# A change to a kernel

A Trainium2 kernel in raw Bass. Each change is traced through the code before it is run; then its result is given, and at the end why.

## The inputs

From the reference program:

~~~python
kernel_name = 'mk_conv_preact_d2_conv_nchw1024_r2_dc38d5'
_drawn_inputs = setup_inputs
def setup_inputs(seed: int=0):
    np.random.seed(seed)
    _w = jnp.asarray
    def _rec_inputs():
        import jax
        import jax.numpy as jnp
        _gk = jax.random.key(seed)
        x = -0.000125 + 0.9999 * jax.random.normal(jax.random.fold_in(_gk, 1), (8, 512, 32, 32), jnp.float32)
        return x
    x = _rec_inputs()
    def _L0_conv_setup():
        import jax, jax.numpy as jnp
        import numpy as np
        CS = 5
        PAD = CS // 2
        EPS = 1e-12
        key = jax.random.key(seed)
        k1, k2, k3 = jax.random.split(key, 3)
        B, C, H, W = (8, 512, 32, 32)
        OC, INC = (512, C + CS * CS)
        feature = jax.random.normal(k1, (B, C, H, W), dtype=jnp.float32)
        conv_w = jax.random.normal(k2, (OC, INC), dtype=jnp.float32) * 0.02
        conv_b = jax.random.normal(k3, (OC,), dtype=jnp.float32) * 0.02
        return {'feature': feature, 'conv_w': conv_w, 'conv_b': conv_b}
    _L0_conv_all = _L0_conv_setup()
    _L0_conv_in = {k: v for k, v in _L0_conv_all.items() if k in ('conv_w', 'conv_b')}
    del _L0_conv_all
    def _L1_conv_setup():
        import jax, jax.numpy as jnp
        import numpy as np
        K = 5
        PAD = K // 2
        EPS = 1e-12
        key = jax.random.key(seed)
        k1, k2, k3 = jax.random.split(key, 3)
        b, c, h, w = (8, 512, 32, 32)
        out_ch = 512
        feature = jax.random.normal(k1, (b, c, h, w), dtype=jnp.float32)
        conv_w = jax.random.normal(k2, (out_ch, c + K * K), dtype=jnp.float32) * 0.02
        conv_b = jax.random.normal(k3, (out_ch,), dtype=jnp.float32) * 0.02
        return {'feature': feature, 'conv_w': conv_w, 'conv_b': conv_b}
    _L1_conv_all = _L1_conv_setup()
    _L1_conv_in = {k: v for k, v in _L1_conv_all.items() if k in ('conv_w', 'conv_b')}
    del _L1_conv_all
    return {'x': x, 'L0_conv_conv_w': _L0_conv_in['conv_w'], 'L0_conv_conv_b': _L0_conv_in['conv_b'], 'L1_conv_conv_w': _L1_conv_in['conv_w'], 'L1_conv_conv_b': _L1_conv_in['conv_b']}
def setup_inputs(seed=0):
    import zlib
    import numpy as np
    out = dict(_drawn_inputs(seed))
    spreads = {}
    factors = {'L0_conv_conv_b': 4.569, 'L1_conv_conv_b': 4.788}
    for name, (base, spread) in spreads.items():
        noise = np.random.default_rng([zlib.crc32(name.encode()), seed]).standard_normal(out[name].shape)
        drawn = base * np.exp(spread * noise) if base else spread * noise
        out[name] = jnp.asarray(drawn.astype(out[name].dtype))
    for name, factor in factors.items():
        out[name] = (out[name] * factor).astype(out[name].dtype)
    return out
~~~

## The kernel

This version passes the check below.

~~~python
from contextlib import ExitStack
import concourse.bass as bass
from concourse import mybir
ALU = mybir.AluOpType
ACT = mybir.ActivationFunctionType
AX = mybir.AxisListType
F32 = mybir.dt.float32
F16 = mybir.dt.float16
I32 = mybir.dt.int32
P = 128
HALF = 512
BATCHES, LAYERS = 8, 2
UNITS = BATCHES * LAYERS
LEAD = 2
RING = 4
V_SCALE = 256.0
W_SCALE = 1024.0
def unit_layer(u):
    if u <= LEAD:
        return 0
    return 1 if u % 2 or u > UNITS - LEAD - 2 else 0
def unit_batch(u):
    if u <= LEAD:
        return u
    if unit_layer(u) == 0:
        return (u + LEAD) // 2
    return (u - LEAD - 1) // 2 if u < UNITS - LEAD else u - BATCHES
ORDER = [(unit_layer(u), unit_batch(u)) for u in range(UNITS)]
assert sorted(ORDER) == [(l, b) for l in range(LAYERS) for b in range(BATCHES)]
FIRST_LOOPED, PERIOD, TRIPS = 3, 4, 2
LAST_LOOPED = FIRST_LOOPED + PERIOD * TRIPS - 1
for _k in range(FIRST_LOOPED - 1, FIRST_LOOPED + PERIOD + 1):
    for _i in range(TRIPS):
        assert unit_layer(_k + PERIOD * _i) == unit_layer(_k)
        assert unit_batch(_k + PERIOD * _i) == unit_batch(_k) + _i * PERIOD // 2
def build(nc, x, w0, b0, w1, b1, out):
    B, C, HI, WI = x.shape
    PIX = HI * WI
    KT = C // P
    CI = w0.shape[1]
    S = 5
    R = S // 2
    NS = S * S
    GROUP = C // 32
    ROWS = P // WI
    BLOCKS = PIX // P
    BAND = (ROWS + 2 * R) * WI
    PAIRS = BLOCKS // 2
    REACH = 2 * R * WI + S
    CENTRE = R * WI + R
    SPAN = HALF // WI
    PW = WI + 2 * R
    PSZ = PW * (HI + 2 * R)
    BACK = 64
    NROWS = BACK + NS + 1
    MIR = (HI - 1) * PW + WI
    GPAD = 64
    GSZ = GPAD + BLOCKS * P * BAND + GPAD
    GROUPS = 2 * KT
    BN = 6
    assert (B, UNITS) == (BATCHES, B * LAYERS) and BAND * 2 == HALF
    weights = (w0, w1)
    biases = (b0, b1)
    x_v = x.rearrange("b (t p) h w -> b p t (h w)", p=P)
    out_v = out.rearrange("b (t p) h w -> b p t (h w)", p=P)
    ctx = ExitStack()
    with ctx:
        def sb(name, shape, dt):
            return ctx.enter_context(nc.sbuf_tensor(name, shape, dt))
        def ps(name, shape, dt):
            return ctx.enter_context(nc.psum_tensor(name, shape, dt))
        def sem(name):
            return ctx.enter_context(nc.semaphore(name))
        band_dram = nc.dram_tensor("band_dram", (2, GSZ), F32)
        rows_dram = nc.dram_tensor("rows_dram", (2, (NS + 1) * PSZ), F32)
        xs = sb("xs", [P, RING, KT, PIX], F32)
        opnd = sb("opnd", [P, RING, 2, KT, PIX], F16)
        wh = sb("wh", [P, LAYERS, KT, C], F16)
        whh = sb("whh", [P, LAYERS, KT, C], F16)
        wl = sb("wl", [P, LAYERS, KT, C], F16)
        wvol = sb("wvol", [P, LAYERS, C], F16)
        vol = sb("vol", [P, PIX], F16)
        v2 = sb("v2", [P, 2, PIX], F32)
        band = sb("band", [P, PAIRS, HALF], F32)
        skew = sb("skew", [P, BLOCKS, REACH], F32)
        nbr = sb("nbr", [P, BLOCKS, NROWS], F32)
        rows = sb("rows", [NROWS, PSZ], F32)
        mirror = sb("mirror", [NS, HI * PW], F32)
        rn_far = sb("rn_far", [NS, HI * PW], F32)
        rn_own = sb("rn_own", [NS, HI * PW], F32)
        corr = sb("corr", [NS, PIX], F32)
        act_out = sb("act_out", [P, 2, HALF], F32)
        ident = sb("ident", [P, P], F32)
        avg = sb("avg", [P, P], F32)
        stats = sb("stats", [P, KT, 2, BN], F32)
        mv = sb("mv", [P, KT, 2], F32)
        gmv = sb("gmv", [P, KT, 2], F32)
        gvar = sb("gvar", [P, KT], F32)
        gstd = sb("gstd", [P, KT], F32)
        grs = sb("grs", [P, KT], F32)
        gtmp = sb("gtmp", [P, KT], F32)
        affine = sb("affine", [P, 2, 2, KT], F32)
        nsq = sb("nsq", [P, BLOCKS], F32)
        nrm = sb("nrm", [P, BLOCKS], F32)
        rn0 = sb("rn0", [P, BLOCKS], F32)
        rtmp = sb("rtmp", [P, BLOCKS], F32)
        rn = sb("rn", [P, BLOCKS], F32)
        carrier = sb("carrier", [P, 16], F32)
        wmax = sb("wmax", [P, LAYERS, KT], F32)
        wup = sb("wup", [P, LAYERS, KT], F32)
        wdown = sb("wdown", [P, LAYERS, KT], F32)
        bias = sb("bias", [P, LAYERS, KT], F32)
        w_raw = [opnd[:, RING - LAYERS + l, :, :, :].rearrange("p a t n -> p (a t n)").bitcast(F32)
                 [:, 0:KT * CI].rearrange("p (t n) -> p t n", t=KT) for l in range(LAYERS)]
        conv_ps = ps("conv_ps", [P, 4, HALF], F32)
        gram_ps = ps("gram_ps", [P, 2, HALF], F32)
        turn_ps = ps("turn_ps", [P, 2, HALF], F32)
        const_step = sem("const_step")
        pads_out = sem("pads_out")
        w_in = [sem(f"w_in{l}") for l in range(LAYERS)]
        x_in = [[sem(f"x_in{q}_{t}") for t in range(KT)] for q in range(2)]
        x_out = [sem(f"x_out{t}") for t in range(KT)]
        w_step = sem("w_step")
        w_turned = sem("w_turned")
        w_high = sem("w_high")
        w_half = sem("w_half")
        w_low = sem("w_low")
        bn_step = sem("bn_step")
        group_avg = sem("group_avg")
        gn_step = sem("gn_step")
        gn_root = sem("gn_root")
        high = sem("high")
        twice = sem("twice")
        low = sem("low")
        gram = sem("gram")
        band_sb = sem("band_sb")
        band_out = sem("band_out")
        skew_in = sem("skew_in")
        rn_step = sem("rn_step")
        rn_root = sem("rn_root")
        turned = sem("turned")
        rows_v = sem("rows_v")
        rows_a = sem("rows_a")
        rows_out = sem("rows_out")
        mirror_in = sem("mirror_in")
        corr_step = sem("corr_step")
        vol_high = sem("vol_high")
        vol_low = sem("vol_low")
        conv = sem("conv")
        relu = sem("relu")
        x_sum = sem("x_sum")
        CONSTS = 11
        BN_STEPS = KT + KT + 2
        GN_STEPS = 11
        RN_STEPS = 8
        CORR_STEPS = 3
        W_STEPS = 6
        W_HIGHS = KT + 2
        W_LOWS = KT + 1
        def wait(eng, s, value):
            if not isinstance(value, int) or value > 0:
                eng.wait_ge(s, value)
        def ring_slot(b):
            return b % RING
        def slots(eng, step):
            for k in range(-1, FIRST_LOOPED):
                step(k, k, 0)
            with eng.Fori(0, TRIPS) as i:
                for k0 in range(FIRST_LOOPED, FIRST_LOOPED + PERIOD):
                    step(k0 + PERIOD * i, k0, i)
            for k in range(LAST_LOOPED + 1, UNITS + 1):
                step(k, k, 0)
        def valid(u):
            return 0 <= u < UNITS
        def w_turned_at(l, n):
            return conv_ps[:, n, :] if l == 0 and n < KT else gram_ps[:, n % 2, :]
        NORM_AT = lambda k0: 6 if k0 == 0 else 2
        TURN_AT = lambda k0: 6 if k0 == 0 else 4
        HOLD = 1
        W_AT = 3
        block = ctx.enter_context(nc.Block())
        @block.sync
        def _(sp):
            def load(b, slot, q):
                for t in range(KT):
                    sp.dma_start(xs[:, slot, t, :], x_v[b, :, t, :]).then_inc(x_in[q][t], 16)
            def load_weights(l):
                sp.dma_start(w_raw[l], weights[l].rearrange("(t p) c -> p t c", p=P)).then_inc(w_in[l], 16)
                with nc.allow_non_contiguous_dma(reason="512 bias values, once"):
                    sp.dma_start(bias[:, l, :], biases[l].rearrange("(t p) -> p t", p=P)).then_inc(w_in[l], 16)
            load(0, 0, 0)
            load(1, 1, 1)
            for l in range(LAYERS):
                load_weights(l)
            sp.wait_ge(const_step, CONSTS)
            for q in range(2):
                sp.dma_start(band_dram[q:q + 1, 0:GPAD], rows[0:1, 0:GPAD]).then_inc(pads_out, 16)
                sp.dma_start(band_dram[q:q + 1, GSZ - GPAD:GSZ], rows[0:1, 0:GPAD]).then_inc(pads_out, 16)
            sp.wait_ge(pads_out, 64)
            sp.wait_ge(bn_step, BN_STEPS)
            load(2, 2, 0)
            def tile_out(k, k0, i, t):
                b = unit_batch(k0 - 1) + 2 * i
                sp.wait_ge(x_sum, GROUPS * (k - 1) + 2 * t + 2)
                sp.dma_start(out_v[b, :, t, :], xs[:, ring_slot(b), t, :]).then_inc(x_out[t], 16)
            def tile_in(k, k0, i, t):
                b_0 = unit_batch(k0 - 1)
                b = b_0 + 2 * i
                if b_0 + RING < BATCHES:
                    sp.wait_ge(x_out[t], 16 * (b + 1))
                    sp.dma_start(xs[:, ring_slot(b), t, :], x_v[b + RING, :, t, :]).then_inc(x_in[b_0 % 2][t], 16)
            def band_through_dram(k, q):
                for p in range(PAIRS):
                    sp.wait_ge(band_sb, PAIRS * k + p + 1)
                    dst = bass.AP(band_dram, q * GSZ + GPAD + 2 * p * P * BAND,
                                  [[BAND, P], [P * BAND, 2], [1, BAND]])
                    sp.dma_start(dst, band[:, p, :].rearrange("p (a n) -> p a n", a=2)).then_inc(band_out, 16)
                sp.wait_ge(band_out, 16 * PAIRS * (k + 1))
                src = bass.AP(band_dram, q * GSZ + GPAD - R, [[BAND + 1, P], [P * BAND, BLOCKS], [1, REACH]])
                sp.dma_start(skew[:, :, :], src).then_inc(skew_in, 16)
            def rows_to_dram(k, q):
                sp.wait_ge(rows_v, k + 1)
                sp.wait_ge(rows_a, k + 1)
                sp.dma_start(rows_dram[q:q + 1, :].rearrange("a (s n) -> (a s) n", s=NS + 1),
                             rows[BACK:NROWS, :]).then_inc(rows_out, 16)
            def views_from_dram(k, q):
                sp.wait_ge(rows_out, 16 * (k + 1))
                base = q * (NS + 1) * PSZ
                sp.dma_start(mirror[:, 0:MIR],
                             bass.AP(rows_dram, base, [[S * PSZ + 1, S], [PSZ + PW, S], [1, MIR]])
                             ).then_inc(mirror_in, 16)
                sp.dma_start(rn_far[:, 0:MIR],
                             bass.AP(rows_dram, base + NS * PSZ, [[1, S], [PW, S], [1, MIR]])
                             ).then_inc(mirror_in, 16)
                sp.dma_start(rn_own[:, 0:MIR],
                             bass.AP(rows_dram, base + NS * PSZ + R * PW + R, [[0, NS], [1, MIR]])
                             ).then_inc(mirror_in, 16)
            def step(k, k0, i):
                finished = valid(k0 - 1) and unit_layer(k0 - 1) == 1
                if valid(k0):
                    band_through_dram(k, k0 % 2)
                if k0 == 0:
                    sp.wait_ge(bn_step, 2 * BN_STEPS)
                    load(3, 3, 1)
                if finished:
                    tile_out(k, k0, i, 0)
                    tile_in(k, k0, i, 0)
                    tile_out(k, k0, i, 1)
                if valid(k0):
                    rows_to_dram(k, k0 % 2)
                if finished:
                    tile_in(k, k0, i, 1)
                if valid(k0):
                    views_from_dram(k, k0 % 2)
                if finished:
                    for t in range(2, KT):
                        tile_out(k, k0, i, t)
                        tile_in(k, k0, i, t)
            slots(sp, step)
            for t in range(KT):
                sp.wait_ge(x_out[t], 16 * BATCHES)
        @block.gpsimd
        def _(pool):
            pool.memset(ident[:, :], 0.0).then_inc(const_step, 1)
            pool.memset(avg[:, :], 1.0 / GROUP).then_inc(const_step, 1)
            pool.wait_ge(const_step, 2)
            pool.affine_select(out=ident[:, :], in_=ident[:, :], compare_op=ALU.not_equal, fill=1.0, base=0,
                               pattern=[[-1, P]], channel_multiplier=1).then_inc(const_step, 1)
            avg_v = avg[:, :].rearrange("p (g c) -> p g c", c=GROUP)
            pool.affine_select(out=avg_v, in_=avg_v, compare_op=ALU.is_ge, fill=0.0, base=0,
                               pattern=[[-GROUP, P // GROUP], [0, GROUP]], channel_multiplier=1
                               ).then_inc(const_step, 1)
            pool.wait_ge(const_step, 4)
            pool.affine_select(out=avg_v, in_=avg_v, compare_op=ALU.is_ge, fill=0.0, base=GROUP - 1,
                               pattern=[[GROUP, P // GROUP], [0, GROUP]], channel_multiplier=-1
                               ).then_inc(const_step, 1)
            pool.memset(rows[:, :], 0.0).then_inc(const_step, 1)
            pool.memset(band[:, 0, 0:R * WI], 0.0).then_inc(const_step, 1)
            pool.memset(band[:, PAIRS - 1, HALF - R * WI:HALF], 0.0).then_inc(const_step, 1)
            pool.memset(vol[:, :], 0.0).then_inc(const_step, 1)
            pool.memset(wvol[:, :, :], 0.0).then_inc(const_step, 1)
            pool.memset(nbr[:, :, NS:BACK], 0.0).then_inc(const_step, 1)
            def half_weights(l):
                for t in range(KT):
                    pool.wait_ge(w_high, W_HIGHS * l + t + 1)
                    pool.tensor_scalar(whh[:, l, t, :], wh[:, l, t, :], 0.5, 1.0, ALU.mult, ALU.mult
                                       ).then_inc(w_half, 1)
            def correlation(k):
                own = rows[0:NS, :].rearrange("s (h w) -> s h w", w=PW)[:, R:R + HI, R:R + WI]
                mir, far, near = (a[:, :].rearrange("s (h w) -> s h w", w=PW)[:, :, 0:WI]
                                  for a in (mirror, rn_far, rn_own))
                dst = corr[:, :].rearrange("s (h w) -> s h w", w=WI)
                pool.wait_ge(mirror_in, 48 * (k + 1))
                pool.wait_ge(rows_v, k + 1)
                pool.wait_ge(rows_a, k + 1)
                pool.tensor_tensor(mir, mir, near, ALU.mult).then_inc(corr_step, 1)
                wait(pool, vol_low, k)
                wait(pool, vol_high, 2 * k)
                pool.tensor_tensor(dst, own, far, ALU.mult).then_inc(corr_step, 1)
                pool.wait_ge(corr_step, CORR_STEPS * k + 2)
                pool.tensor_tensor(dst, dst, mir, ALU.add).then_inc(corr_step, 1)
            def step(k, k0, i):
                if k0 < LAYERS and valid(k0):
                    half_weights(k0)
                if valid(k0):
                    correlation(k)
            slots(pool, step)
        @block.tensor
        def _(pe):
            pe.wait_ge(const_step, CONSTS)
            def average(u):
                pe.wait_ge(bn_step, BN_STEPS * (u + 1))
                wait(pe, rows_v, u - 1)
                pe.matmul(turn_ps[:, 0, 0:2 * KT], avg[:, :], mv[:, :, :].rearrange("p t s -> p (t s)"),
                          start=True, stop=True).then_inc(group_avg, 1)
            def turn_weights(l, n):
                pe.wait_ge(w_step, W_STEPS * (l + 1))
                bank = w_turned_at(l, n)
                if n == KT or n < 2:
                    pe.wait_ge(band_sb, PAIRS * (l + 1))
                if l == 1 and n >= 2:
                    pe.wait_ge(w_low, W_LOWS + n - 1)
                for m in range(KT):
                    cols = slice(n * P, (n + 1) * P) if n < KT else slice(C, CI)
                    last = pe.transpose(bank[0:cols.stop - cols.start, m * P:(m + 1) * P],
                                        w_raw[l][:, m, cols], ident[:, :])
                last.then_inc(w_turned, 1)
            def channels(u, slot, l, g):
                m, n = g // 2, g % 2
                wait(pe, relu, GROUPS * u + g - 3)
                for t in range(KT):
                    for w, part in ((wh, 0), (wl, 0), (whh, 1)):
                        pe.matmul(conv_ps[:, g % 4, :], w[:, l, t, m * P:(m + 1) * P],
                                  opnd[:, slot, part, t, n * HALF:(n + 1) * HALF],
                                  start=(t == 0 and w is wh), stop=False)
            def volume(l, g):
                m, n = g // 2, g % 2
                pe.matmul(conv_ps[:, g % 4, :], wvol[0:96, l, m * P:(m + 1) * P],
                          vol[0:96, n * HALF:(n + 1) * HALF], start=False, stop=True).then_inc(conv, 1)
            def step(k, k0, i):
                if valid(k0):
                    slot = k0 % RING
                    pe.wait_ge(high, KT * (k + 1))
                    pe.wait_ge(low, KT * (k + 1))
                    if k0 in (1, 2):
                        pe.wait_ge(w_low, W_LOWS * k0)
                    for p in range(PAIRS):
                        wait(pe, band_sb, PAIRS * k + p - 1)
                        for j in range(2 * p, 2 * p + 2):
                            r0 = max(ROWS * j - R, 0)
                            r1 = min(ROWS * (j + 1) + R, HI)
                            at = (j % 2) * BAND + (r0 - (ROWS * j - R)) * WI
                            for t in range(KT):
                                for part in range(2):
                                    last = pe.matmul(gram_ps[:, p % 2, at:at + (r1 - r0) * WI],
                                                     opnd[:, slot, 0, t, j * P:(j + 1) * P],
                                                     opnd[:, slot, part, t, r0 * WI:r1 * WI],
                                                     start=(t == 0 and part == 0),
                                                     stop=(t == KT - 1 and part == 1))
                        last.then_inc(gram, 1)
                u0 = k0 - 1
                if valid(u0):
                    u = k - 1
                    l = unit_layer(u0)
                    slot = u0 % RING
                for g in range(GROUPS):
                    if valid(k0 + 1) and g == 2:
                        average(k + 1)
                    if k0 == 0 and g == 3:
                        for n in range(KT + 1):
                            turn_weights(0, n)
                    if k0 == 1 and g >= W_AT:
                        turn_weights(1, g - W_AT)
                    if valid(k0) and g == TURN_AT(k0):
                        pe.wait_ge(rn_step, RN_STEPS * (k + 1))
                        if valid(k0 + 1):
                            pe.wait_ge(gn_step, GN_STEPS * (k + 1) + 1)
                        for j in range(BLOCKS):
                            last = pe.transpose(turn_ps[0:NROWS, j * P // HALF, j * P % HALF:j * P % HALF + P],
                                                nbr[:, j, :], ident[:, :])
                        last.then_inc(turned, 1)
                    if not valid(u0):
                        continue
                    if u0 in (0, LEAD + 1) and g == 0:
                        pe.wait_ge(w_half, KT * (l + 1))
                        pe.wait_ge(w_low, W_LOWS * (l + 1))
                    channels(u, slot, l, g)
                    hold = 3 if u0 in (0, UNITS - 1) else HOLD
                    if g == hold:
                        pe.wait_ge(vol_high, 2 * (u + 1))
                        pe.wait_ge(vol_low, u + 1)
                        for h in range(hold):
                            volume(l, h)
                    if g >= hold:
                        volume(l, g)
            slots(pe, step)
        @block.scalar
        def _(act):
            act.wait_ge(const_step, CONSTS)
            act.activation(carrier[:, 8:9], ident[:, 0:1], ACT.Sqrt)
            def high_weights(l, n):
                act.wait_ge(w_turned, (KT + 1) * l + n + 1)
                if n < KT:
                    act.activation(wh[:, l, n, :], w_turned_at(l, n), ACT.Copy).then_inc(w_high, 1)
                    return
                for at in (0, 32):
                    act.activation(wvol[at:at + NS, l, :], w_turned_at(l, n)[0:NS, :], ACT.Copy
                                   ).then_inc(w_high, 1)
            def norm_tile(u, u0, i, t):
                xt = xs[:, ring_slot(unit_batch(u0) + 2 * i), t, :]
                act.activation(opnd[:, u0 % RING, 0, t, :], xt, ACT.Identity, bias=affine[:, 0, 1, t:t + 1],
                               scale=affine[:, 0, 0, t:t + 1]).then_inc(high, 1)
            def volume_high(u):
                act.wait_ge(corr_step, CORR_STEPS * (u + 1))
                wait(act, conv, GROUPS * u)
                for at in (0, 64):
                    act.activation(vol[at:at + NS, :], corr[:, :], ACT.Copy, scale=V_SCALE / 2
                                   ).then_inc(vol_high, 1)
            def step(k, k0, i):
                u0, u = k0 - 1, k - 1
                for p in range(PAIRS):
                    if valid(k0):
                        act.wait_ge(gram, PAIRS * k + p + 1)
                        if p == 0:
                            wait(act, band_out, 16 * PAIRS * k)
                        a = R * WI if p == 0 else 0
                        z = HALF - (R * WI if p == PAIRS - 1 else 0)
                        act.activation(band[:, p, a:z], gram_ps[:, p % 2, a:z], ACT.Copy).then_inc(band_sb, 1)
                if valid(u0):
                    volume_high(u)
                for g in range(GROUPS):
                    if g == 2 and valid(k0 + 1):
                        act.wait_ge(gn_step, GN_STEPS * (k + 1) + 4)
                        act.activation(gstd[:, :], gvar[:, :], ACT.Sqrt).then_inc(gn_root, 1)
                    if g == NORM_AT(k0) and valid(k0):
                        act.wait_ge(rn_step, RN_STEPS * k + 1)
                        act.activation(nrm[:, :], nsq[:, :], ACT.Sqrt).then_inc(rn_root, 1)
                    if 2 <= g < 2 + KT and valid(k0 + 1):
                        if g == 2:
                            act.wait_ge(gn_step, GN_STEPS * (k + 2))
                        if k0 in (1, 2):
                            act.wait_ge(w_turned, (KT + 1) * k0)
                        norm_tile(k + 1, k0 + 1, i, g - 2)
                    if k0 == 0 and g == 7:
                        for n in range(KT + 1):
                            high_weights(0, n)
                    if k0 == 1 and g >= W_AT:
                        high_weights(1, g - W_AT)
                    if g == TURN_AT(k0) and valid(k0):
                        act.wait_ge(turned, k + 1)
                        wait(act, rows_out, 16 * k)
                        wait(act, corr_step, CORR_STEPS * k)
                        inner = rows[:, :].rearrange("s (h w) -> s h w", w=PW)[:, R + SPAN:R + 2 * SPAN, R:R + WI]
                        act.activation(inner, turn_ps[0:NROWS, 1, :].rearrange("s (h w) -> s h w", w=WI),
                                       ACT.Copy).then_inc(rows_a, 1)
                    if valid(u0):
                        l = unit_layer(u0)
                        m = g // 2
                        act.wait_ge(conv, GROUPS * u + g + 1)
                        wait(act, x_sum, GROUPS * u + g - 1)
                        act.activation(act_out[:, g % 2, :], conv_ps[:, g % 4, :], ACT.Relu,
                                       bias=bias[:, l, m:m + 1], scale=wdown[:, l, m:m + 1]).then_inc(relu, 1)
            slots(act, step)
        @block.vector
        def _(dve):
            dve.wait_ge(const_step, CONSTS)
            def carry_dve(at):
                dve.memset(carrier[:, at:at + 1], 0.0)
            def unit_stats(k, k0, i):
                u, u0 = k + 1, k0 + 1
                b_0 = unit_batch(u0)
                slot = ring_slot(b_0 + 2 * i)
                base = BN_STEPS * u
                if unit_layer(u0) == 1:
                    wait(dve, x_sum, GROUPS * (u - 2))
                    if not isinstance(u, int):
                        carry_dve(KT)
                for t in range(KT):
                    if unit_layer(u0) == 0:
                        dve.wait_ge(x_in[b_0 % 2][t], 16 * (b_0 // 2 + 1 + i))
                        if not isinstance(u, int):
                            carry_dve(t)
                    for h in range(2):
                        last = dve.bn_stats(stats[:, t, h, :], xs[:, slot, t, h * HALF:(h + 1) * HALF])
                    last.then_inc(bn_step, 1)
                if k0 >= 0:
                    dve.wait_ge(group_avg, u)
                wait(dve, bn_step, base + KT)
                if not isinstance(u, int):
                    carry_dve(KT + 1)
                for t in range(KT):
                    dve.bn_aggr(mv[:, t, :], stats[:, t, :, :].rearrange("p h s -> p (h s)")).then_inc(bn_step, 1)
                dve.wait_ge(bn_step, base + 2 * KT)
                dve.tensor_tensor(gtmp[:, :], mv[:, :, 0], mv[:, :, 0], ALU.mult).then_inc(bn_step, 1)
                dve.wait_ge(bn_step, base + 2 * KT + 1)
                dve.tensor_tensor(mv[:, :, 1], mv[:, :, 1], gtmp[:, :], ALU.add).then_inc(bn_step, 1)
                if valid(k0 - 1):
                    volume_low(k)
            def unit_affine(k, k0):
                u = k + 1
                base = GN_STEPS * u
                dve.wait_ge(group_avg, u + 1)
                dve.tensor_copy(gmv[:, :, :].rearrange("p t s -> p (t s)"), turn_ps[:, 0, 0:2 * KT]
                                ).then_inc(gn_step, 1)
                dve.wait_ge(gn_step, base + 1)
                dve.tensor_tensor(gtmp[:, :], gmv[:, :, 0], gmv[:, :, 0], ALU.mult).then_inc(gn_step, 1)
                dve.wait_ge(gn_step, base + 2)
                dve.tensor_tensor(gvar[:, :], gmv[:, :, 1], gtmp[:, :], ALU.subtract).then_inc(gn_step, 1)
                dve.wait_ge(gn_step, base + 3)
                dve.tensor_scalar(gvar[:, :], gvar[:, :], 0.0, 1e-5, ALU.max, ALU.add).then_inc(gn_step, 1)
                dve.wait_ge(gn_root, u + 1)
                dve.reciprocal(grs[:, :], gstd[:, :]).then_inc(gn_step, 1)
                dve.wait_ge(gn_step, base + 5)
                dve.tensor_tensor(gtmp[:, :], grs[:, :], grs[:, :], ALU.mult).then_inc(gn_step, 1)
                dve.wait_ge(gn_step, base + 6)
                dve.tensor_tensor(gtmp[:, :], gtmp[:, :], gvar[:, :], ALU.mult).then_inc(gn_step, 1)
                dve.wait_ge(gn_step, base + 7)
                dve.tensor_scalar(gtmp[:, :], gtmp[:, :], -0.5, 1.5, ALU.mult, ALU.add).then_inc(gn_step, 1)
                dve.wait_ge(gn_step, base + 8)
                wait(dve, high, KT * u)
                dve.scalar_tensor_tensor(out=affine[:, 0, 0, :], in0=grs[:, :], scalar=V_SCALE, in1=gtmp[:, :],
                                         op0=ALU.mult, op1=ALU.mult).then_inc(gn_step, 1)
                dve.wait_ge(gn_step, base + 9)
                dve.scalar_tensor_tensor(out=affine[:, 0, 1, :], in0=gmv[:, :, 0], scalar=-1.0,
                                         in1=affine[:, 0, 0, :], op0=ALU.mult, op1=ALU.mult).then_inc(gn_step, 1)
                dve.wait_ge(gn_step, base + 10)
                dve.tensor_scalar(affine[:, 1, :, :], affine[:, 0, :, :], 2.0, None, ALU.mult).then_inc(gn_step, 1)
            def low_tile(k, k0, i, t):
                u, slot = k + 1, (k0 + 1) % RING
                dve.wait_ge(gn_step, GN_STEPS * (k + 2))
                wait(dve, low, KT * u + t - 1)
                dve.tensor_scalar(v2[:, t % 2, :], xs[:, ring_slot(unit_batch(k0 + 1) + 2 * i), t, :],
                                  affine[:, 1, 0, t:t + 1], affine[:, 1, 1, t:t + 1], ALU.mult, ALU.add
                                  ).then_inc(twice, 1)
                dve.wait_ge(high, KT * u + t + 1)
                dve.wait_ge(twice, KT * u + t + 1)
                dve.scalar_tensor_tensor(out=opnd[:, slot, 1, t, :], in0=opnd[:, slot, 0, t, :], scalar=-2.0,
                                         in1=v2[:, t % 2, :], op0=ALU.mult, op1=ALU.add).then_inc(low, 1)
            def volume_low(k):
                u = k - 1
                dve.wait_ge(vol_high, 2 * u + 1)
                dve.scalar_tensor_tensor(out=vol[32:32 + NS, :], in0=corr[:, :], scalar=V_SCALE / 2,
                                         in1=vol[0:NS, :], op0=ALU.mult, op1=ALU.subtract).then_inc(vol_low, 1)
            def norms(k):
                base = RN_STEPS * k
                dve.wait_ge(skew_in, 16 * (k + 1))
                dve.tensor_scalar(nsq[:, :], skew[:, :, CENTRE], (V_SCALE * 1e-12) ** 2, None, ALU.max
                                  ).then_inc(rn_step, 1)
            def neighbours(k):
                base = RN_STEPS * k
                dve.wait_ge(rn_root, k + 1)
                dve.reciprocal(rn0[:, :], nrm[:, :]).then_inc(rn_step, 1)
                dve.wait_ge(rn_step, base + 2)
                dve.tensor_tensor(rtmp[:, :], rn0[:, :], rn0[:, :], ALU.mult).then_inc(rn_step, 1)
                dve.wait_ge(rn_step, base + 3)
                dve.tensor_tensor(rtmp[:, :], rtmp[:, :], nsq[:, :], ALU.mult).then_inc(rn_step, 1)
                dve.wait_ge(rn_step, base + 4)
                dve.tensor_scalar(rtmp[:, :], rtmp[:, :], -0.5, 1.5, ALU.mult, ALU.add).then_inc(rn_step, 1)
                dve.wait_ge(rn_step, base + 5)
                wait(dve, turned, k)
                dve.tensor_tensor(nbr[:, :, NROWS - 1], rn0[:, :], rtmp[:, :], ALU.mult).then_inc(rn_step, 1)
                dve.wait_ge(rn_step, base + 6)
                sk, n = skew[:, :, :], nbr[:, :, :]
                scale = bass.AP(n.tensor, n.offset + NROWS - 1, [list(n.ap[0]), [NROWS, BLOCKS], [0, S], [0, S]])
                for at, first, step_ in ((0, 0, 1), (BACK, REACH - 1, -1)):
                    src = bass.AP(sk.tensor, sk.offset + first,
                                  [list(sk.ap[0]), [REACH, BLOCKS], [step_, S], [step_ * WI, S]])
                    dst = bass.AP(n.tensor, n.offset + at, [list(n.ap[0]), [NROWS, BLOCKS], [S, S], [1, S]])
                    dve.tensor_tensor(dst, src, scale, ALU.mult).then_inc(rn_step, 1)
            def scale_weights(l):
                base = W_STEPS * l
                dve.wait_ge(w_in[l], 32)
                dve.tensor_reduce(wmax[:, l, :], w_raw[l], AX.X, ALU.max, apply_absolute_value=True
                                  ).then_inc(w_step, 1)
                dve.wait_ge(w_step, base + 1)
                dve.tensor_scalar(wmax[:, l, :], wmax[:, l, :], 2.0 ** -100, 2.0 ** 100, ALU.max, ALU.min
                                  ).then_inc(w_step, 1)
                dve.wait_ge(w_step, base + 2)
                bits = wmax[:, l, :].bitcast(I32)
                dve.tensor_scalar(bits, bits, 0x7F800000, None, ALU.bitwise_and).then_inc(w_step, 1)
                dve.wait_ge(w_step, base + 3)
                dve.reciprocal(wup[:, l, :], wmax[:, l, :]).then_inc(w_step, 1)
                dve.tensor_scalar(wdown[:, l, :], wmax[:, l, :], 1.0 / (W_SCALE * V_SCALE), None, ALU.mult
                                  ).then_inc(w_step, 1)
                dve.wait_ge(w_step, base + 4)
                for m in range(KT):
                    last = dve.tensor_scalar(w_raw[l][:, m, :], w_raw[l][:, m, :], wup[:, l, m:m + 1], W_SCALE,
                                             ALU.mult, ALU.mult)
                last.then_inc(w_step, 1)
            def low_weights(l, n):
                if n < KT:
                    dve.wait_ge(w_high, W_HIGHS * l + n + 1)
                    dve.tensor_tensor(wl[:, l, n, :], w_turned_at(l, n), wh[:, l, n, :], ALU.subtract
                                      ).then_inc(w_low, 1)
                    return
                dve.wait_ge(w_high, W_HIGHS * (l + 1))
                dve.tensor_tensor(wvol[64:64 + NS, l, :], w_turned_at(l, n)[0:NS, :], wvol[0:NS, l, :],
                                  ALU.subtract).then_inc(w_low, 1)
            def step(k, k0, i):
                u0, u = k0 - 1, k - 1
                if valid(k0 + 1):
                    unit_stats(k, k0, i)
                elif valid(u0):
                    volume_low(k)
                if k0 == 0:
                    scale_weights(0)
                for g in range(GROUPS):
                    if g == 2 and valid(k0 + 1):
                        unit_affine(k, k0)
                    if g == NORM_AT(k0) and valid(k0):
                        norms(k)
                        neighbours(k)
                    if 2 <= g < 2 + KT and valid(k0 + 1):
                        low_tile(k, k0, i, g - 2)
                    if k0 == 0 and g == 7:
                        for n in range(KT + 1):
                            low_weights(0, n)
                        scale_weights(1)
                    if k0 == 1 and g >= W_AT:
                        low_weights(1, g - W_AT)
                    if g == TURN_AT(k0) and valid(k0):
                        dve.wait_ge(turned, k + 1)
                        wait(dve, corr_step, CORR_STEPS * k)
                        wait(dve, rows_out, 16 * k)
                        inner = rows[:, :].rearrange("s (h w) -> s h w", w=PW)[:, R:R + SPAN, R:R + WI]
                        dve.tensor_copy(inner, turn_ps[0:NROWS, 0, :].rearrange("s (h w) -> s h w", w=WI)
                                        ).then_inc(rows_v, 1)
                    if valid(u0):
                        m, n = g // 2, g % 2
                        xt = xs[:, ring_slot(unit_batch(u0) + 2 * i), m, n * HALF:(n + 1) * HALF]
                        dve.wait_ge(relu, GROUPS * u + g + 1)
                        dve.tensor_tensor(xt, xt, act_out[:, g % 2, :], ALU.add).then_inc(x_sum, 1)
            slots(dve, step)
_INS = ['x', 'L0_conv_conv_w', 'L0_conv_conv_b', 'L1_conv_conv_w', 'L1_conv_conv_b']
def kernel(**inputs):
    import numpy as _np
    import concourse.bacc as _bacc
    from concourse import mybir as _mybir
    from concourse.bass_utils import run_bass_kernel_spmd as _run
    nc = _bacc.Bacc("TRN2", target_bir_lowering=False, num_devices=1)
    arrays, args = {}, []
    for name in _INS:
        a = _np.ascontiguousarray(inputs[name])
        arrays[f"in_{name}_dram"] = a
        args.append(nc.dram_tensor(f"in_{name}_dram", a.shape, _mybir.dt.from_np(a.dtype), kind="ExternalInput").ap())
    x = arrays["in_x_dram"]
    out = nc.dram_tensor("out_0_dram", x.shape, _mybir.dt.from_np(x.dtype), kind="ExternalOutput").ap()
    build(nc, *args, out)
    r = _run(nc, [arrays], core_ids=[0])
    return r.results[0]["out_0_dram"]
~~~

## The check

Each version is built for the chip and then run in the instruction-level simulator with its race detector on. The run must end, and the outputs must be finite and agree with the reference within bounds. A version can fail by a data race, a semaphore race, a deadlock, NaN or inf, wrong values, a read of memory that it has not written, or a refusal by the build. The simulator fills memory that was never written with NaN and refuses most reads of bytes that still belong to an earlier tile. The race detector takes semaphore waits and drains, with what follows from them, as order. Queue order serves between TensorE's matmuls and transposes, except in the row-tile case below; on another engine it does not order a compute instruction's write after an earlier compute instruction's read, whatever the distance. It also counts as data races, when nothing orders them, two engines on one PSUM bank and 32-partition quadrant, reads included; two matmuls from different row tiles of one tiling mode into one bank and quadrant; and two Pool instructions in which different Q7 cores both read or both write the same 16 partitions, the cores being counted from each operand's start partition. A wait on an engine's compute instruction covers its earlier compute instructions. Most reads of SBUF or PSUM bytes last written under another tensor's name are refused, padding included.

## Change 1, to the kernel above

~~~diff
--- before.py
+++ after.py
@@ -121,6 +121,7 @@
         x_in = [[sem(f"x_in{q}_{t}") for t in range(KT)] for q in range(2)]
         x_out = [sem(f"x_out{t}") for t in range(KT)]
         w_step = sem("w_step")
+        w_scaled = sem("w_scaled")
         w_turned = sem("w_turned")
         w_high = sem("w_high")
         w_half = sem("w_half")
@@ -154,7 +155,7 @@
         GN_STEPS = 11
         RN_STEPS = 8
         CORR_STEPS = 3
-        W_STEPS = 6
+        W_STEPS = 5
         W_HIGHS = KT + 2
         W_LOWS = KT + 1
         def wait(eng, s, value):
@@ -174,8 +175,9 @@
             return 0 <= u < UNITS
         def w_turned_at(l, n):
             return conv_ps[:, n, :] if l == 0 and n < KT else gram_ps[:, n % 2, :]
-        NORM_AT = lambda k0: 6 if k0 == 0 else 2
-        TURN_AT = lambda k0: 6 if k0 == 0 else 4
+        FIRST_AT = lambda k0: 0 if k0 == 1 else 2
+        NORM_AT = lambda k0: {0: 4, 1: 1}.get(k0, 2)
+        TURN_AT = lambda k0: {0: 5, 1: 3}.get(k0, 4)
         HOLD = 1
         W_AT = 3
         block = ctx.enter_context(nc.Block())
@@ -255,6 +257,7 @@
                 if finished:
                     for t in range(2, KT):
                         tile_out(k, k0, i, t)
+                    for t in range(2, KT):
                         tile_in(k, k0, i, t)
             slots(sp, step)
             for t in range(KT):
@@ -280,6 +283,12 @@
             pool.memset(vol[:, :], 0.0).then_inc(const_step, 1)
             pool.memset(wvol[:, :, :], 0.0).then_inc(const_step, 1)
             pool.memset(nbr[:, :, NS:BACK], 0.0).then_inc(const_step, 1)
+            def scaled_weights(l):
+                pool.wait_ge(w_step, W_STEPS * (l + 1))
+                for m in range(KT):
+                    last = pool.tensor_scalar(w_raw[l][:, m, :], w_raw[l][:, m, :], wup[:, l, m:m + 1], W_SCALE,
+                                              ALU.mult, ALU.mult)
+                last.then_inc(w_scaled, 1)
             def half_weights(l):
                 for t in range(KT):
                     pool.wait_ge(w_high, W_HIGHS * l + t + 1)
@@ -300,10 +309,14 @@
                 pool.wait_ge(corr_step, CORR_STEPS * k + 2)
                 pool.tensor_tensor(dst, dst, mir, ALU.add).then_inc(corr_step, 1)
             def step(k, k0, i):
-                if k0 < LAYERS and valid(k0):
-                    half_weights(k0)
+                if k0 == 0:
+                    scaled_weights(0)
+                    half_weights(0)
                 if valid(k0):
                     correlation(k)
+                if k0 == 0:
+                    scaled_weights(1)
+                    half_weights(1)
             slots(pool, step)
         @block.tensor
         def _(pe):
@@ -314,7 +327,7 @@
                 pe.matmul(turn_ps[:, 0, 0:2 * KT], avg[:, :], mv[:, :, :].rearrange("p t s -> p (t s)"),
                           start=True, stop=True).then_inc(group_avg, 1)
             def turn_weights(l, n):
-                pe.wait_ge(w_step, W_STEPS * (l + 1))
+                pe.wait_ge(w_scaled, l + 1)
                 bank = w_turned_at(l, n)
                 if n == KT or n < 2:
                     pe.wait_ge(band_sb, PAIRS * (l + 1))
@@ -364,7 +377,7 @@
                     l = unit_layer(u0)
                     slot = u0 % RING
                 for g in range(GROUPS):
-                    if valid(k0 + 1) and g == 2:
+                    if valid(k0 + 1) and g == (1 if k0 == 1 else 2):
                         average(k + 1)
                     if k0 == 0 and g == 3:
                         for n in range(KT + 1):
@@ -429,18 +442,19 @@
                 if valid(u0):
                     volume_high(u)
                 for g in range(GROUPS):
-                    if g == 2 and valid(k0 + 1):
+                    if g == FIRST_AT(k0) and valid(k0 + 1):
                         act.wait_ge(gn_step, GN_STEPS * (k + 1) + 4)
                         act.activation(gstd[:, :], gvar[:, :], ACT.Sqrt).then_inc(gn_root, 1)
                     if g == NORM_AT(k0) and valid(k0):
                         act.wait_ge(rn_step, RN_STEPS * k + 1)
                         act.activation(nrm[:, :], nsq[:, :], ACT.Sqrt).then_inc(rn_root, 1)
-                    if 2 <= g < 2 + KT and valid(k0 + 1):
-                        if g == 2:
+                    t = g - FIRST_AT(k0)
+                    if 0 <= t < KT and valid(k0 + 1):
+                        if t == 0:
                             act.wait_ge(gn_step, GN_STEPS * (k + 2))
                         if k0 in (1, 2):
                             act.wait_ge(w_turned, (KT + 1) * k0)
-                        norm_tile(k + 1, k0 + 1, i, g - 2)
+                        norm_tile(k + 1, k0 + 1, i, t)
                     if k0 == 0 and g == 7:
                         for n in range(KT + 1):
                             high_weights(0, n)
@@ -567,6 +581,13 @@
                                   [list(sk.ap[0]), [REACH, BLOCKS], [step_, S], [step_ * WI, S]])
                     dst = bass.AP(n.tensor, n.offset + at, [list(n.ap[0]), [NROWS, BLOCKS], [S, S], [1, S]])
                     dve.tensor_tensor(dst, src, scale, ALU.mult).then_inc(rn_step, 1)
+            def first_rows(k):
+                dve.wait_ge(turned, k + 1)
+                wait(dve, corr_step, CORR_STEPS * k)
+                wait(dve, rows_out, 16 * k)
+                inner = rows[:, :].rearrange("s (h w) -> s h w", w=PW)[:, R:R + SPAN, R:R + WI]
+                dve.tensor_copy(inner, turn_ps[0:NROWS, 0, :].rearrange("s (h w) -> s h w", w=WI)
+                                ).then_inc(rows_v, 1)
             def scale_weights(l):
                 base = W_STEPS * l
                 dve.wait_ge(w_in[l], 32)
@@ -583,10 +604,6 @@
                 dve.tensor_scalar(wdown[:, l, :], wmax[:, l, :], 1.0 / (W_SCALE * V_SCALE), None, ALU.mult
                                   ).then_inc(w_step, 1)
                 dve.wait_ge(w_step, base + 4)
-                for m in range(KT):
-                    last = dve.tensor_scalar(w_raw[l][:, m, :], w_raw[l][:, m, :], wup[:, l, m:m + 1], W_SCALE,
-                                             ALU.mult, ALU.mult)
-                last.then_inc(w_step, 1)
             def low_weights(l, n):
                 if n < KT:
                     dve.wait_ge(w_high, W_HIGHS * l + n + 1)
@@ -605,26 +622,24 @@
                 if k0 == 0:
                     scale_weights(0)
                 for g in range(GROUPS):
-                    if g == 2 and valid(k0 + 1):
+                    if g == FIRST_AT(k0) and valid(k0 + 1):
                         unit_affine(k, k0)
                     if g == NORM_AT(k0) and valid(k0):
                         norms(k)
                         neighbours(k)
-                    if 2 <= g < 2 + KT and valid(k0 + 1):
-                        low_tile(k, k0, i, g - 2)
+                    if k0 == 0 and g == TURN_AT(k0):
+                        first_rows(k)
+                    t = g - FIRST_AT(k0)
+                    if 0 <= t < KT and valid(k0 + 1):
+                        low_tile(k, k0, i, t)
                     if k0 == 0 and g == 7:
                         for n in range(KT + 1):
                             low_weights(0, n)
                         scale_weights(1)
                     if k0 == 1 and g >= W_AT:
                         low_weights(1, g - W_AT)
-                    if g == TURN_AT(k0) and valid(k0):
-                        dve.wait_ge(turned, k + 1)
-                        wait(dve, corr_step, CORR_STEPS * k)
-                        wait(dve, rows_out, 16 * k)
-                        inner = rows[:, :].rearrange("s (h w) -> s h w", w=PW)[:, R:R + SPAN, R:R + WI]
-                        dve.tensor_copy(inner, turn_ps[0:NROWS, 0, :].rearrange("s (h w) -> s h w", w=WI)
-                                        ).then_inc(rows_v, 1)
+                    if k0 != 0 and g == TURN_AT(k0) and valid(k0):
+                        first_rows(k)
                     if valid(u0):
                         m, n = g // 2, g % 2
                         xt = xs[:, ring_slot(unit_batch(u0) + 2 * i), m, n * HALF:(n + 1) * HALF]
~~~

### Trace

1. The diff, hunk by hunk.
 - New semaphore `w_scaled`.
 - `W_STEPS` goes 6 to 5.
 - New `FIRST_AT` (0 for k0=1, else 2). `NORM_AT` becomes 4 for k0=0, 1 for k0=1, else 2. `TURN_AT` becomes 5 for k0=0, 3 for k0=1, else 4.
 - Sync: the `tile_out` calls for t=2,3 precede both `tile_in` calls (xs, `x_out`, `x_in`).
 - Pool: new `scaled_weights(l)`, scaling `w_raw[l]` in place by `wup`. The step calls weights 0, correlation(0), weights 1.
 - Tensor: `turn_weights` waits `w_scaled`; `average` moves to g=1 for k0=1 (turn_ps bank 0).
 - Scalar: the group root and `norm_tile` start at `FIRST_AT`.
 - Vector: `first_rows` is factored out; the `w_raw` scaling loop goes; the group loop is reindexed, and for k0=0 `first_rows` precedes `low_tile`.

2. `W_STEPS`. What is left in `scale_weights` increments `w_step` at the reduce (1), clamp (2), mask (3), reciprocal (4) and `wdown` (5). That makes 5 per layer, and the inner waits base+1 to base+4 still fit. Pool waits `w_step` >= 5 for l=0 and 10 for l=1, which covers the reduce's read of `w_raw` and the write of `wup`. The count agrees.

3. Pool operands. `w_raw[l][:, m, :]` is [128, 537] fp32 in SBUF, and `wup[:, l, m:m+1]` is a [128,1] fp32 scalar in SBUF. No PSUM is touched, which the Trainium skill forbids for GpSimd. The four instructions take disjoint m and all start at partition 0, so each Q7 core keeps its own 16 partitions. `w_raw` lies in opnd slots 2 and 3. `norm_tile` writes slot 2 in step k0=1 after `w_turned` >= 5 and slot 3 in step k0=2 after `w_turned` >= 10. The turning transposes follow `pe.wait_ge(w_scaled, l + 1)`, so Pool's writes come before them. The reuse is ordered.

4. Pool order. `half_weights(0)` needs `w_high` from the Scalar engine at k0=0, g=7. Does anything before that need correlation(0)? At k0=0 Scalar waits only `corr_step` >= 0, which `wait` drops. Tensor's `turn_weights(0, n)` at g=3 needs `w_scaled` >= 1 and `band_sb` >= 4, both earlier. No cycle here.

5. Step k0=0 in the groups.
 - g=2: Vector runs `unit_affine` and `low_tile` 0; Scalar supplies the root and `norm_tile` 0.
 - g=4: Vector's `norms(0)` and `neighbours(0)` pair with Scalar's root. Earlier low tiles 0 and 1 need high tiles from Scalar's g=2 and g=3.
 - g=5: Tensor waits `rn_step` >= 8 and `gn_step` >= 12, then increments `turned`. Vector's `first_rows(0)` waits `turned` >= 1, then `low_tile` 3 needs a high tile that Scalar issues before its own `turned` wait.
 - g=7: weights.
 
 With k0=0, u0 = -1 is invalid, so no convolution or relu wait lies between groups. This step completes.

6. Step k0=1 start. Tensor's grams wait `high` >= 8, `low` >= 8 and `w_low` >= 5, all from step 0. Vector's `unit_stats` for u=2 waits the x loads, and `volume_low(1)` for u=0 needs `vol_high` >= 1. Scalar's `volume_high(0)` needs `corr_step` >= 3, from Pool's correlation(0) after `half_weights(0)`. Both are reachable.

7. Step k0=1, group 0, where u0 = 0 is valid.
 - Vector: `unit_affine` waits `group_avg` >= 3. Tensor runs g=0 `channels` (the relu argument is -3, dropped), then `average(2)` at g=1, waiting `bn_step` >= 30 and `rows_v` >= 1. So `group_avg` reaches 3.
 - Vector's `low_tile` 0 and Scalar's `norm_tile` 0 proceed.
 - Scalar ends g=0 with `act.wait_ge(conv, GROUPS * u + g + 1)`, that is `conv` >= 1.
 - Vector ends g=0 with `dve.wait_ge(relu, GROUPS * u + g + 1)`, that is `relu` >= 1.

8. Who makes `conv` 1? Only `volume`, through `.then_inc(conv, 1)`. Tensor has `hold = 3 if u0 in (0, UNITS - 1) else HOLD`, so for u0=0 the hold is 3. At g = 0, 1, 2 only `channels` runs, with `stop=False` and no increment. The first `volume` call stands at g=3, under `if g == hold`.

9. What lies before it in Tensor's g=3? In order: `turn_weights(1, 0)`, then `if valid(k0) and g == TURN_AT(k0)`, now true because `TURN_AT(1)` is 3. That block waits `rn_step` >= 8*(1+1) = 16. After it come `channels` g=3 and `volume(l, 0)`.

 Who brings `rn_step` from 8 to 16? Only `norms(1)` and `neighbours(1)` on Vector, at `NORM_AT(1)` = 1, in group 1. Group 1 follows Vector's group-0 wait for `relu` >= 1.

10. Could `relu` be 1 already? The only `relu` increment is Scalar's Relu activation under `if valid(u0)`; u0=0 first occurs in this step, so it stands at 0. Could `rn_step` be ahead? `RN_STEPS` is 8: one in `norms` and seven in `neighbours` (reciprocal, square, product, Newton factor, scale column, two tensor products), so step 0 leaves exactly 8. Could Tensor skip the turn? `valid(1)` holds and queue order in the program puts the wait first.

 The cycle is: Tensor g=3 waits `rn_step` 16; Vector g=0 waits `relu` 1; Scalar g=0 waits `conv` 1; Tensor's first `conv` increment is behind its `rn_step` wait.

11. Comparison with the old constants, to test the count. With `TURN_AT(1)` = 4, Tensor at g=3 issued volumes 0 to 3 before any `rn_step` 16 wait, so Vector passed groups 0 and 1 and reached `NORM_AT` = 2. The new values put both the turn at the hold group and the norm past group 0, and that is what closes the loop.

12. Earlier races? `average(2)` at g=1 writes turn_ps bank 0 after `rows_v` >= 1, which covers Vector's read in `first_rows(0)`. Scalar reads bank 1 only. `affine` for u=2 is rewritten after `high` >= 8, and Vector's own unit-1 reads are covered through `low` >= 8, which Tensor awaited before `average(2)`. `nsq` and `nbr` are not reached a second time. The `tile_out` reorder applies to finished layer-1 units only, later than the stall. `turn_weights(1, 0)` needs `w_scaled` >= 2; Pool gives it after correlation(0) and Vector's `scale_weights(1)` at k0=0, g=7, so that wait alone would pass.

13. Weighing. The Pool scaling and the semaphore recount hold. The three-engine cycle in step k0=1 is fixed by program order and literal counts, so it occurs on every schedule, and nothing found earlier fails first. The forecast is a hang in the second unit, with Tensor at `rn_step` 16, Scalar at `conv` 1 and Vector at `relu` 1.

Verdict before the run: it deadlocks (chance of passing: 3 in 100).

### Result

The version deadlocked.

~~~text
DeadlockException: Deadlock detected!
simulate(): machine quiescent with 20 timeline(s) still parked — deadlock:
  core 0 I-1005: parked on SemWait { wait: SyncWait { sync_type: semaphore, id: 133, ant_name: Some("rn_step"), wait_mode: sem_ge_imm, wait_value: Some(16), wait_reg: None }, receive_overhead_ns: 12 }
  core 0 I-108: parked on SemWait { wait: SyncWait { sync_type: semaphore, id: 136, ant_name: Some("rows_v"), wait_mode: sem_ge_imm, wait_value: Some(2), wait_reg: None }, receive_overhead_ns: 0 }
  core 0 I-3412: parked on SemWait { wait: SyncWait { sync_type: semaphore, id: 143, ant_name: Some("conv"), wait_mode: sem_ge_imm, wait_value: Some(1), wait_reg: None }, receive_overhead_ns: 8 }
  core 0 I-4520: parked on SemWait { wait: SyncWait { sync_type: semaphore, id: 144, ant_name: Some("relu"), wait_mode: sem_ge_imm, wait_value: Some(1), wait_reg: None }, receive_overhead_ns: 7 }
[cut]
~~~

## Trying a fix

Step 10 found this loop: `rn_step` 16 is Tensor's wait, `conv` 1 Scalar's and `relu` 1 Vector's; `rows_v` 2 is Sync's wait downstream in `rows_to_dram(1)`. Setting `NORM_AT(1)` to 0 puts the norms before both group-0 convolution waits and keeps the early turn.

~~~diff
--- before.py
+++ after.py
@@ -177,5 +177,5 @@
             return conv_ps[:, n, :] if l == 0 and n < KT else gram_ps[:, n % 2, :]
         FIRST_AT = lambda k0: 0 if k0 == 1 else 2
-        NORM_AT = lambda k0: {0: 4, 1: 1}.get(k0, 2)
+        NORM_AT = lambda k0: {0: 4, 1: 0}.get(k0, 2)
         TURN_AT = lambda k0: {0: 5, 1: 3}.get(k0, 4)
         HOLD = 1
~~~

Vector now brings `rn_step` to 16 before waiting for `relu` 1, and Scalar supplies `rn_root` 2 before waiting for `conv` 1. Both engines take the group root before the norm root. `average(2)` stands before Tensor's turn, so `group_avg` 3 and `gn_step` 23 arrive. `skew_in` 32 needs no convolution. No count or buffer size changes. The remaining risk is a race in the moved weight scaling that the hang hid; the waits found there order it. Chance of passing: 90 in 100.

The patched version passed the check.

The pass confirms that the closed loop was the only failure the check met. The patched version was not run on a chip. The patch cures the fault and keeps the turn in group 3. What it gives up is order: Vector's group-0 `relu` wait and Scalar's group-0 `conv` wait now stand behind the norm work, though the first `conv` stood behind `rn_step` 16 already. `TURN_AT(1)`, which was 4 before the change, was another place to mend.

## Why change 1 failed

The rule comes from the code: each engine runs its program in order, so a wait must not stand ahead of an increment that the awaited engine needs first. Before the change, `TURN_AT(1)` of 4 protected these lines: Tensor issued volumes 0 to 3 in group 3, ahead of the turn's wait. A chip would hang too; the Trainium skill's page on debugging hangs names unsatisfiable semaphore waits as a usual cause (not run).

The trace in hindsight. Steps 8 to 10 decided it, and they hold.

Step 11 names two positions that the loop needs together: the turn at the hold group and the norm past group 0. Only the first is new, since the old `NORM_AT` for k0=1 was 2, already past group 0. Of the change's moves, only the turn's from 4 to 3 closes the loop. The patched version keeps the turn at 3 and opens the loop from the other side, with the norm in group 0.

Its pass settles, for the simulator, the doubts on Pool scaling, `W_STEPS` of 5, `average` at group 1 and the `tile_out` reorder, as they stand together. No step rested on left-out lines.

To carry over. When a wait is moved to an earlier place in a multi-engine pipeline, or the increment that it counts to a later one, check on every unit whether the waiting engine still issues, ahead of the wait, the increments that the awaited engine needs first. Units with settings of their own need a separate look: here the larger hold of the first and the last unit delays those increments.
